# Second-layer gate logits moved from TensorE to VectorE, with the gate weights spread over all partitions in the window PSUM banks

A Trainium2 kernel in raw Bass, reviewed for correctness before it was run.

## The reference

~~~python
import numpy as np
import jax
import jax.numpy as jnp
def _softmax(x, axis=-1):
    return jax.nn.softmax(x, axis=axis)
def _gelu(x):
    return jax.nn.gelu(x, approximate=True)
def _silu(x):
    return jax.nn.silu(x)
def _sigmoid(x):
    return jax.nn.sigmoid(x)
def _layernorm(x, axis=-1, eps=1e-05):
    m = jnp.mean(x, axis=axis, keepdims=True)
    v = jnp.var(x, axis=axis, keepdims=True)
    return (x - m) / jnp.sqrt(v + eps)
def _scatter_add(tgt, idx, src, axis=0):
    return tgt.at[idx].add(src)
def _segment_sum(src, seg, n):
    return jax.ops.segment_sum(src, seg, n)
kernel_name = 'mk_gnn_preln_d1_gnn_r8_7dddfc'
def setup_inputs(seed: int=0):
    np.random.seed(seed)
    _w = jnp.asarray
    def _rec_inputs():
        import jax
        import jax.numpy as jnp
        _gk = jax.random.key(seed)
        x = -0.0003713 + 1 * jax.random.normal(jax.random.fold_in(_gk, 1), (6250, 256), jnp.float32)
        _s = jax.random.randint(jax.random.fold_in(_gk, 2), (50000,), 0, 6250, jnp.int32)
        _d = jax.random.randint(jax.random.fold_in(_gk, 3), (50000,), 0, 6250, jnp.int32)
        _loop = jnp.arange(6250, dtype=jnp.int32)
        src = jnp.concatenate([_s, _d, _loop])
        dst = jnp.concatenate([_d, _s, _loop])
        _o = jnp.argsort(dst, stable=True)
        src = src[_o]
        dst = dst[_o]
        return (x, src, dst)
    x, src, dst = _rec_inputs()
    def _L0_gnn_setup():
        import jax, jax.numpy as jnp
        import numpy as np
        N, E, D, K, L = (6250, 200000, 256, 4, 2)
        TAU = 1.0
        def _scatter_mean(src, row, num_segments):
            sums = jax.ops.segment_sum(src, row, num_segments=num_segments)
            cnt = jax.ops.segment_sum(jnp.ones((src.shape[0],), dtype=src.dtype), row, num_segments=num_segments)
            return sums / jnp.maximum(cnt, 1.0)[:, None]
        key = jax.random.key(seed)
        k1, k2, k3, k4, k5 = jax.random.split(key, 5)
        x = jax.random.normal(k1, (N, D), dtype=jnp.float32)
        edge_index = jax.random.randint(k2, (2, E), 0, N, dtype=jnp.int64)
        lim_w = float(np.sqrt(6.0 / (2 * D + D)))
        W = jax.random.uniform(k3, (L, K, 2 * D, D), minval=-lim_w, maxval=lim_w, dtype=jnp.float32)
        lim_e = float(np.sqrt(1.0 / D))
        envW = jax.random.uniform(k4, (L, D, K), minval=-lim_e, maxval=lim_e, dtype=jnp.float32)
        envb = jax.random.uniform(k5, (L, K), minval=-lim_e, maxval=lim_e, dtype=jnp.float32)
        return {'x': x, 'edge_index': edge_index, 'W': W, 'envW': envW, 'envb': envb}
    _L0_gnn_all = _L0_gnn_setup()
    _L0_gnn_in = {k: v for k, v in _L0_gnn_all.items() if k in ('W', 'envW', 'envb')}
    del _L0_gnn_all
    return {'x': x, 'src': src, 'dst': dst, 'L0_gnn_W': _L0_gnn_in['W'], 'L0_gnn_envW': _L0_gnn_in['envW'], 'L0_gnn_envb': _L0_gnn_in['envb']}
def reference(x, src, dst, L0_gnn_W, L0_gnn_envW, L0_gnn_envb):
    import jax
    import jax.numpy as jnp
    def _L0_gnn_ref(x, edge_index, W, envW, envb):
        import jax, jax.numpy as jnp
        import numpy as np
        N, E, D, K, L = (6250, 200000, 256, 4, 2)
        TAU = 1.0
        def _scatter_mean(src, row, num_segments):
            sums = jax.ops.segment_sum(src, row, num_segments=num_segments)
            cnt = jax.ops.segment_sum(jnp.ones((src.shape[0],), dtype=src.dtype), row, num_segments=num_segments)
            return sums / jnp.maximum(cnt, 1.0)[:, None]
        row, col = (edge_index[0], edge_index[1])
        z = x
        for l in range(L):
            logits = z @ envW[l] + envb[l]
            weights = jax.nn.softmax(logits / TAU, axis=-1)
            agg = _scatter_mean(z[col], row, N)
            combined = jnp.concatenate([agg, z], axis=-1)
            outputs = jnp.einsum('nd,kdo->nko', combined, W[l]) + z[:, None, :]
            z = jnp.einsum('nk,nko->no', weights, outputs)
            z = jax.nn.relu(z)
        return z
    edge_index = jnp.stack([src, dst])
    h = jnp.maximum(_layernorm(x, axis=-1), 0.0)
    x = x + _L0_gnn_ref(h, edge_index, L0_gnn_W, L0_gnn_envW, L0_gnn_envb)
    return x
_drawn_inputs = setup_inputs
def setup_inputs(seed=0):
    import zlib
    import numpy as np
    out = dict(_drawn_inputs(seed))
    spreads = {}
    factors = {'L0_gnn_envb': 4.672}
    for name, (base, spread) in spreads.items():
        noise = np.random.default_rng([zlib.crc32(name.encode()), seed]).standard_normal(out[name].shape)
        drawn = base * np.exp(spread * noise) if base else spread * noise
        out[name] = jnp.asarray(drawn.astype(out[name].dtype))
    for name, factor in factors.items():
        out[name] = (out[name] * factor).astype(out[name].dtype)
    return out
~~~

## The kernel before

This version passed the check below.

Parts that the change does not touch are left out, as marked.

~~~python
from contextlib import ExitStack
import concourse.bass as bass
from concourse import mybir
P = 128
ALU = mybir.AluOpType
ACT = mybir.ActivationFunctionType
AX = mybir.AxisListType
F32 = mybir.dt.float32
BF16 = mybir.dt.bfloat16
F16 = mybir.dt.float16
F32R = mybir.dt.float32r
I32 = mybir.dt.int32
I16 = mybir.dt.int16
U8 = mybir.dt.uint8
LN_EPS = 1e-5
NO_NODE = 1 << 20
FAR = 1 << 14
UT = 2
RU = 12
LOAD = 7
PER_ROUND = 2
DENSE_AT = 1
WIN = 5
PAIRS_IN = (7, 6)
FIRST_GROUPS = 4
LO_BITS = 15
HIGH_BITS = -(1 << 12)
STAGE = 4
def gnn_kernel(nc, x, src, dst, W, envW, envb, out):
    N, D = x.shape
    E = src.shape[0]
    L, K, D2, _ = W.shape
    DC = D // P
    CC = D2 // P
    NB = -(-N // P)
    TAIL = N - (NB - 1) * P
    R = (NB - 1) // (PER_ROUND + 1)
    SPARSE = R * PER_ROUND + 1
    DENSE = R
    R_ALL = (NB - 1) // PER_ROUND
    ORDER = PER_ROUND + 1
    assert SPARSE + DENSE == NB and L == 2 and TAIL < P and DENSE_AT == PER_ROUND - 1
    assert R_ALL * PER_ROUND + 1 == NB
    U = -(-E // (P * UT * RU)) * RU
    TURNS_ALL = U // RU
    TILES = U * UT
    PAIRS = TILES // 2
    STREAM = (NB - 1) * (U - 1) + U
    CH = next(c for c in range(1, 99) if PAIRS % c == 0 and PAIRS // c <= P)
    PR = PAIRS // CH
    assert UT == 2 and RU % 2 == 0 and STREAM < (1 << LO_BITS) and NB * P < FAR < 1 << 15
    XG = -(-NB // LOAD)
    HALF = K * D // 2
    assert PAIRS <= HALF
    WPB = -(-P // WIN)
    WPAIRS = WPB // 2
    WINS = DENSE * WPB
    WC = next(c for c in range(1, 99) if DENSE % c == 0 and WINS // c <= P)
    WP = WINS // WC
    KEYS = NB * WIN
    assert WPB % 2 == 0 and sum(PAIRS_IN) == WPAIRS and len(PAIRS_IN) == PER_ROUND and 2 * KEYS <= 512
    assert WINS <= HALF and E >= P
    DIV = 1024 // WIN + 1
    assert all((b * DIV) >> 10 == b // WIN for b in range(P))
    ROW = 2 * D + 2
    STAGES = -(-NB // STAGE)
    SLOTS = RU * UT
# ... lines 68 to 70 left out
    BP = 0
    DM = NB + 1
    RR = DM + R_ALL + 2
    TT = RR + 1
    PN = TT + 1
    ctx = ExitStack()
    def sb(name, shape, dt=F32):
        return ctx.enter_context(nc.sbuf_tensor(name, shape, dt))
    def psum(name, shape):
        return ctx.enter_context(nc.psum_tensor(name, shape, F32))
    def sem(name):
        return ctx.enter_context(nc.semaphore(name))
# ... lines 83 to 85 left out
    with ctx:
        zp_dram = [nc.dram_tensor(f"zp{l}_dram", (NB * P, 2 * D), F32).ap() for l in range(L)]
        a_dram = nc.dram_tensor("a_dram", (DENSE, P, NB * P), U8).ap()
        src_dram = nc.dram_tensor("src_dram", (P, TILES), I32).ap()
# ... lines 90 to 172 left out
        s_key = [sem(f"keys{i}_ready") for i in range(2)]
        s_keyfree = [sem(f"keys{i}_free") for i in range(2)]
        s_win = [sem(f"window_pair{p}_summed") for p in range(2)]
        s_wfree = [sem(f"window_pair{p}_free") for p in range(2)]
        s_evac = sem("window_pair_moved")
        s_ast = sem("counts_stored")
        s_ald = sem("counts_loaded")
        s_staged = sem("count_stage_filled")
        s_sfree = sem("count_stage_free")
        s_agg = sem("sums_ready")
        s_mean = sem("mean_ready")
        s_zin = sem("z_in_ready")
        s_turnz = sem("z_turned")
        s_turnm = sem("mean_turned")
        s_Tz = sem("turned_z_copied")
        s_Tm = sem("turned_mean_copied")
        s_logit = sem("logits_ready")
        s_lgfree = sem("logits_taken")
        s_nmax = sem("negmax_ready")
        s_ex = sem("exp_ready")
        s_wts = sem("weights_ready")
        s_zs = sem("z_scaled")
        s_half = [sem(f"mix_half{i}_ready") for i in range(2)]
        s_mixfree = [sem(f"mix_half{i}_taken") for i in range(2)]
        s_over = sem("block_over")
        s_hi = sem("z_out_ready")
        s_lo = sem("parts_ready")
        s_hls = sem("z1_parts_stored")
        s_z1 = [sem(f"layer_stored_for_{e}") for e in ("gpsimd", "sync")]
        s_zused = sem("dense_sums_taken")
        s_zkept = sem("rounds_stored")
        s_zload = [sem(f"z1_parts{g}_loaded") for g in range(XG)]
        s_xin = sem("x_block_loaded")
# ... lines 206 to 209 left out
        def ed(name, shape, dt=F32):
            return edge_ctx.enter_context(nc.sbuf_tensor(name, shape, dt))
        def edges(name, dt=F32):
            return ed(name, [PR, CH, 2 * P], dt)[:]
        with edge_ctx:
            src_i = edges("src_i", I32)
# ... lines 216 to 256 left out
            CONSTS = 14
            ROWS_AT, EDGES_AT = 3, 4
# ... lines 259 to 289 left out
            with nc.Block() as block:
# ... lines 291 to 324 left out
                def _(pool):
                    last = CH - 1
                    nc.gpsimd.memset(src_i[:, last, :], 0).then_inc(s_pad, 1)
                    nc.gpsimd.memset(dst_i[:, last, :], NO_NODE).then_inc(s_pad, 1)
                    nc.gpsimd.memset(ident[:], 0.0).then_inc(s_pool0, 1)
                    pool.wait_ge(s_pool0, 1)
                    nc.gpsimd.affine_select(out=ident[:], in_=ident[:], compare_op=ALU.not_equal, fill=1.0, base=0,
# ... lines 332 to 341 left out
                    nc.gpsimd.iota(win_edge[:], pattern=[[P, DENSE], [WIN, WPB]], base=SPARSE * P, channel_multiplier=0,
                                   allow_small_or_imprecise_dtypes=True).then_inc(s_const, 1)
                    count_up(win_base, KEYS, WINS, SPARSE * WPB * KEYS).then_inc(s_const, 1)
                    count_up(all_lo, U - 1, NB, 0).then_inc(s_const, 1)
# ... lines 346 to 359 left out
                def _(dve):
                    def settle(ins):
                        ins.then_inc(s_vec, 1)
                        take(dve, s_vec)
                    def row_stats(g):
                        a, b = xrange(g)
                        dve.wait_ge(s_x[g], 32 if b == NB and b - 1 > a else 16)
                        for t in range(a, b):
                            nc.vector.bn_stats(stats[:, t - a, :], value(t)).then_inc(s_stat, 1)
# ... lines 369 to 371 left out
                    def row_norms(g):
# ... lines 373 to 376 left out
                        nc.vector.scalar_tensor_tensor(out=nbias[:, a:b], in0=mv[:, a:b, 0], scalar=-1.0,
                                                       in1=rstd[:, a:b], op0=ALU.mult,
                                                       op1=ALU.mult).then_inc(s_norm, 1)
                    def take_high(g):
                        a, b = xrange(g)
# ... lines 382 to 437 left out
                    def sum_falls():
# ... lines 439 to 442 left out
                        settle(nc.vector.tensor_tensor(fall[:, :, 0:2], dst_i[:, :, 0:2 * P:P],
                                                       nxt_i[:, :, P - 1:2 * P:P], ALU.is_equal))
                        nc.vector.reduce_sum(falls[:, 1:2], fall[:, :, 0:2], AX.XY).then_inc(s_cmp2, 1)
                    dve.wait_ge(s_src, edge_dmas(0))
                    nc.vector.tensor_copy(src_f, src_i).then_inc(s_srcf, 1)
# ... lines 448 to 475 left out
                def _(act):
                    act.wait_ge(s_const, CONSTS)
                    def roots(g):
                        a, b = xrange(g)
                        act.wait_ge(s_aggr, b)
                        nc.scalar.activation(std[:, a:b], mv[:, a:b, 1], ACT.Sqrt, bias=eps[:, 0:1]).then_inc(s_std, 1)
                    def place_high(g):
                        a, b = xrange(g)
# ... lines 484 to 487 left out
                    for g in range(XG):
                        a, b = xrange(g)
                        act.wait_ge(s_norm, 2 * g + 2)
                        for t in range(a, b):
                            if t == b - 2 and g + 1 < XG:
                                roots(g + 1)
                            nc.scalar.activation(value(t), value(t), ACT.Relu,
                                                 bias=nbias[:, t:t + 1], scale=rstd[:, t:t + 1]).then_inc(s_h, 1)
                        if g:
                            place_high(g - 1)
                    place_high(XG - 1)
                @block.tensor
                def _(pe):
                    pe.wait_ge(s_const, CONSTS)
                    def turn_edges(i):
# ... lines 503 to 506 left out
                        for c in range(CH):
                            mm = pe.transpose(mix_ps[h][:, c * PR:(c + 1) * PR], edges[:, c, h * P:(h + 1) * P],
                                              ident[0:PR, 0:PR])
                        mm.then_inc(s_turned, 1)
                    def of_block(c):
                        return slice(c * WP, (c + 1) * WP)
# ... lines 513 to 521 left out
                    for c in range(WC):
                        mm = pe.matmul(win_ps[1][0:WP, c:c + 1], edge_row[:, of_block(c)], ones_row[:, 0:1], start=True,
                                       stop=True)
                    mm.then_inc(s_thr, 1)
                    for i in range(2, 4):
                        turn_edges(i)
                    pe.wait_ge(s_first, 1)
                    for c in range(WC):
                        pe.matmul(turn_row[:, of_block(c)], first_f[:, c:c + 1], ident[0:WP, 0:WP], start=True, stop=True)
                    for i in range(2):
                        pe.wait_ge(s_winf, i + 1)
                        for c in range(WC):
                            mm = pe.transpose(win_ps[i][:, of_block(c)], win_f[i][:, c, :], ident[0:WP, 0:WP])
                    mm.then_inc(s_wturn, 1)
                    counts = lg_ps[0:1, 0:NB + 2]
                    pe.wait_ge(s_cmp2, CH + 1)
                    for c in range(CH):
                        pe.matmul(counts[:, 0:NB], ones_col[0:PR, :], dst_f[:, c, 0:NB], start=(c == 0),
                                  stop=(c == CH - 1))
                    pe.matmul(counts[:, NB:NB + 2], ones_col[0:PR, :], falls[:], start=True,
                              stop=True).then_inc(s_count, 1)
                    pe.wait_ge(s_moved, 4)
                    pe.wait_ge(s_env, 16 * (L + 1))
                    pe.matmul(mix_ps[0][:, 0:L * K], ones_row, envb_sb[0:1, :, :], start=True,
                              stop=True).then_inc(s_bias, 1)
        main_ctx = ExitStack()
        def mb(name, shape, dt=F32):
            return main_ctx.enter_context(nc.sbuf_tensor(name, shape, dt))
        STRAIGHT, PLACES = 9, 10
        EARLY = 8
        with main_ctx:
            ring = mb("ring", [P, RU, UT, ROW], F32R)
            onehot = mb("onehot", [P, PLACES, UT, P], F32R)
            counts_sb = mb("counts_sb", [P, NB, P], U8)
            win_lo = mb("win_lo", [P, 2 * max(PAIRS_IN), P], BF16)
            win_key = mb("win_key", [P, 2 * max(PAIRS_IN), KEYS], BF16)
            stage = mb("stage", [P, 2, STAGE, P], F32R)
            def rounds_of(eng):
                return eng.value_load(plan[0:1, RR:RR + 1], min_val=R, max_val=R_ALL)
            def turns_of(eng):
                units = eng.value_load(plan[0:1, TT:TT + 1], min_val=2 * RU, max_val=STREAM + RU - 1)
                return nc.s_assert_within(eng.snap(units // RU), 2, -(-STREAM // RU),
                                          skip_runtime_bounds_check_because="units + RU - 1 over RU")
            def sparse_block(eng, r, i):
                return nc.s_assert_within(eng.snap(r * PER_ROUND + i), 0, NB - 1,
                                          skip_runtime_bounds_check_because="rounds * blocks_per_round < NB")
            def block_of(eng, r, dn, k):
                if k <= DENSE_AT:
                    return sparse_block(eng, r, k)
                if k == DENSE_AT + 1:
                    return eng.snap(dn + SPARSE)
                return sparse_block(eng, r, k - 1)
            def dense_no(eng, r):
                return eng.value_load(plan[0:1, bass.ds(r + DM, 1)], min_val=0, max_val=DENSE - 1)
            def units_of(eng, blk):
                packed = eng.value_load(plan[0:1, bass.ds(blk + BP, 1)], min_val=1 << LO_BITS,
# ... lines 578 to 580 left out
                hi = nc.s_assert_within(eng.snap(packed >> LO_BITS), 1, STREAM,
                                        skip_runtime_bounds_check_because="packed so")
                return lo, hi
            def unit_no(u):
                return nc.s_assert_within(u, 0, STREAM - 1,
                                          skip_runtime_bounds_check_because="lo <= unit < hi <= stream")
            GROUP_AT = {2: 0, 0: 1}
            def bank_of(k):
                return 1 if k == DENSE_AT else 0
            PAIR_FROM = [sum(PAIRS_IN[:g]) for g in range(PER_ROUND + 1)]
            def reload_rows(eng, g):
# ... lines 592 to 594 left out
            with nc.Block() as block:
# ... lines 596 to 657 left out
                def _(dve):
                    def settle(ins):
                        ins.then_inc(s_vec, 1)
                        take(dve, s_vec)
                    def make_plan():
# ... lines 663 to 764 left out
                    def look_ahead(blk):
# ... lines 766 to 770 left out
                        settle(nc.vector.tensor_scalar(nodes[:], lo16[:], block_base[:, bass.ds(at, 1)], None,
                                                       ALU.add))
                    def compare_ahead():
                        lo = unit_no(dve.snap(next_lo))
# ... lines 775 to 793 left out
                    def window_keys(dn, g, i):
                        a, b = (0, 2) if i == 0 else (2, PAIRS_IN[g])
                        take(dve, s_keyfree[i])
                        w = nc.s_assert_within(dve.snap(dn * WPB + 2 * (PAIR_FROM[g] + a)), 0, WINS - 2 * (b - a),
                                               skip_runtime_bounds_check_because="windows of one block")
                        n = 2 * (b - a)
                        nc.vector.tensor_tensor(
                            win_lo[:, 2 * a:2 * b, :], lo16[:].unsqueeze(1).to_broadcast([P, n, P]),
                            lo_w[:, bass.ds(w, n)].unsqueeze(2).to_broadcast([P, n, P]), ALU.is_equal)
                        nc.vector.tensor_tensor(
                            win_key[:, 2 * a:2 * b, :], key16[:].unsqueeze(1).to_broadcast([P, n, KEYS]),
                            key_w[:, bass.ds(w, n)].unsqueeze(2).to_broadcast([P, n, KEYS]),
                            ALU.is_equal).then_inc(s_key[i], 1)
                    def keep_z(blk):
                        whole = zp[:, bass.ds(blk, 1), :]
                        nc.vector.tensor_tensor(z_in[:], whole[:, :, 0:D].bitcast(F32),
                                                whole[:, :, D:2 * D].bitcast(F32), ALU.add).then_inc(s_zin, 1)
                    def take_mean(l, blk, bank):
                        take(dve, s_agg)
                        if l == 0:
                            settle(nc.vector.tensor_scalar(cnt[:], agg_ps[:, bank, D:D + 1], 1.0, None, ALU.max))
                            settle(nc.vector.reciprocal(rcnt[:, bass.ds(blk, 1)], cnt[:]))
                        nc.vector.tensor_scalar(mean[:], agg_ps[:, bank, 0:D], rcnt[:, bass.ds(blk, 1)], None,
                                                ALU.mult).then_inc(s_mean, 1)
                    def take_logits(l):
                        take(dve, s_logit)
                        settle(nc.vector.tensor_tensor(logits[:], lg_ps[:, 0:K], bias[:, l * K:(l + 1) * K], ALU.add))
                        dve.sem_inc(s_lgfree, 1)
                        nc.vector.tensor_reduce(negmax[:], logits[:], AX.X, ALU.max, negate=True).then_inc(s_nmax, 1)
                    def take_weights():
                        take(dve, s_ex)
                        settle(nc.vector.reciprocal(rsum[:], ex[:, K:K + 1]))
                        nc.vector.tensor_scalar(wts[:], ex[:], rsum[:, 0:1], None, ALU.mult).then_inc(s_wts, 1)
                    def combine_half(i):
                        take(dve, s_half[i])
                        for k in range(K // 2):
                            ins = nc.vector.scalar_tensor_tensor(
                                out=mix[:], in0=mix_ps[i][:, k * D:(k + 1) * D],
                                scalar=wts[:, i * (K // 2) + k:i * (K // 2) + k + 1], in1=mix[:],
                                op0=ALU.mult, op1=ALU.add)
                            if i and k == K // 2 - 1:
                                ins.then_inc(s_over, 1)
                            else:
                                settle(ins)
                        if i == 0:
                            dve.sem_inc(s_mixfree[0], 1)
                    def result():
                        take(dve, s_over)
                        dve.sem_inc(s_mixfree[1], 1)
                        take(dve, s_xin, 16)
                        take(dve, s_ofree)
                        nc.vector.scalar_tensor_tensor(out=z_out[:], in0=mix[:], scalar=0.0, in1=x_in,
                                                       op0=ALU.max, op1=ALU.add).then_inc(s_res, 1)
                    def split():
                        take(dve, s_hi)
                        settle(nc.vector.tensor_scalar(parts[:, 0:D].bitcast(I32), z_out[:].bitcast(I32), HIGH_BITS,
                                                       None, ALU.bitwise_and))
                        nc.vector.tensor_tensor(parts[:, D:2 * D], z_out[:], parts[:, 0:D],
                                                ALU.subtract).then_inc(s_lo, 1)
                    for l in range(L):
                        first = l == 0
                        zero = dve.snap(rounds * 0)
                        compare_first(sparse_block(dve, zero, 0))
                        for part in range(3):
                            compare_next(sparse_block(dve, zero, 0), part)
                        if not first:
                            dve.wait_ge(s_zload[0], 16)
                        keep_z(0)
                        compare_rest()
                        if first:
                            make_keys()
                            window_keys(zero, 0, 0)
                            window_keys(zero, 0, 1)
                        take_mean(l, sparse_block(dve, zero, 0), 0)
                        look_ahead(sparse_block(dve, zero, 1))
                        compare_ahead()
                        compare_more()
                        if first:
                            window_keys(zero, 1, 0)
                        dve.reg_mov(table_now, zero)
                        with dve.Fori(0, rounds) as r:
                            for k in range(ORDER):
                                take_logits(l)
                                if k == 0:
# ... lines 878 to 885 left out
                                if k == DENSE_AT:
                                    compare_next(following, 1)
                                    compare_next(following, 2)
                                if first and k == 0:
                                    window_keys(dn, 1, 1)
                                elif k == 0:
                                    compare_rest()
                                if k == DENSE_AT + 1:
                                    compare_rest()
                                if first and k:
                                    split()
                                if first and k == PER_ROUND:
                                    window_keys(dn1, 1, 0)
                                if not first and k <= DENSE_AT:
                                    for g in range(0 if k == 0 else FIRST_GROUPS, FIRST_GROUPS if k == 0 else XG):
                                        dve.wait_ge(s_zload[g], 16)
                                take(dve, s_zs)
                                keep_z(block_of(dve, r, dn, k + 1))
                                if first and k == 0:
                                    compare_rest()
                                if first and k == DENSE_AT:
                                    window_keys(dn1, 0, 0)
                                    window_keys(dn1, 0, 1)
                                if k == PER_ROUND:
                                    more = dve.snap(r + 1)
                                    look_ahead(nc.s_assert_within(
                                        dve.snap(more * PER_ROUND + 1), 0, NB,
                                        skip_runtime_bounds_check_because="one past the last block at most"))
                                combine_half(0)
                                take_mean(l, block_of(dve, r, dn, k + 1), bank_of(k))
                                if first and k == DENSE_AT:
                                    dve.sem_inc(s_zused, 1)
                                if k < PER_ROUND and k != DENSE_AT:
                                    compare_first(sparse_block(dve, r, k + 2 if k < DENSE_AT else k + 1))
                                elif k == PER_ROUND:
                                    with dve.If(more < rounds):
                                        compare_ahead()
                                combine_half(1)
                                if k == PER_ROUND:
                                    with dve.If(more < rounds):
                                        compare_more()
                                if not first:
                                    result()
                            if first:
                                split()
                            dve.reg_mov(table_now, dn1)
                        take_logits(l)
                        take_weights()
                        take(dve, s_zs)
                        combine_half(0)
                        combine_half(1)
                        if first:
                            split()
                        else:
                            result()
                @block.scalar
                def _(act):
# ... lines 943 to 946 left out
                    rounds = rounds_of(act)
                    act.sem_inc(s_hls, 16)
                    act.sem_inc(s_out, 16)
                    for p in range(2):
                        act.sem_inc(s_wfree[p], 1)
                    act.sem_inc(s_sfree, 2)
                    def fill_stage(g):
                        take(act, s_sfree)
# ... lines 955 to 957 left out
                    def move_pair(g, j):
                        p = j % 2
                        take(act, s_win[p])
                        if j == 1:
                            act.sem_inc(s_keyfree[0], 1)
                        if j == PAIRS_IN[g] - 1:
                            act.sem_inc(s_keyfree[1], 1)
                        at = 2 * WIN * (PAIR_FROM[g] + j)
# ... lines 966 to 980 left out
                    SHARE = -(-NB // PER_ROUND)
# ... lines 982 to 986 left out
                    def copy_z():
                        take(act, s_turnz)
                        nc.scalar.activation(turned_z[:], turn_ps[:, 0, :, :], ACT.Copy).then_inc(s_Tz, 1)
                    def copy_mean():
                        take(act, s_turnm)
                        nc.scalar.activation(turned_m[:], turn_ps[:, 1, :, :], ACT.Copy).then_inc(s_Tm, 1)
                    def fetch_x(blk):
                        with act.If(blk < NB - 1):
                            whole = nc.s_assert_within(blk, 0, NB - 2,
                                                       skip_runtime_bounds_check_because="just compared")
                            act.dma_start(x_in, x[bass.ds(whole * P, P), :]).then_inc(s_xin, 16)
                        with act.Else():
                            act.dma_start(parts[0:TAIL, 0:D], x[(NB - 1) * P:N, :]).then_inc(s_xin, 16)
# ... lines 1000 to 1003 left out
                    def scale_z(l):
                        take(act, s_wts)
                        nc.scalar.activation(mix[:], z_in[:], ACT.Copy, scale=wts[:, K:K + 1]).then_inc(s_zs, 1)
                        if l == L - 1:
                            take(act, s_out, 16)
# ... lines 1009 to 1015 left out
                    def finish(l, blk):
# ... lines 1017 to 1020 left out
                        else:
                            take(act, s_res)
                            with act.If(blk < NB - 1):
                                whole = nc.s_assert_within(blk, 0, NB - 2,
                                                           skip_runtime_bounds_check_because="just compared")
                                act.dma_start(out[bass.ds(whole * P, P), :], z_out[:]).then_inc(s_out, 16)
                            with act.Else():
                                act.dma_start(out[(NB - 1) * P:N, :], z_out[0:TAIL, :]).then_inc(s_out, 16)
# ... lines 1029 to 1127 left out
                def _(pe):
# ... lines 1129 to 1131 left out
                    def turn_z():
                        take(pe, s_zin)
                        for c in range(DC):
                            mm = pe.transpose(turn_ps[:, 0, c, :], z_in[:, c * P:(c + 1) * P], ident[:])
                        mm.then_inc(s_turnz, 1)
                    def turn_mean():
                        take(pe, s_mean)
                        for c in range(DC):
                            mm = pe.transpose(turn_ps[:, 1, c, :], mean[:, c * P:(c + 1) * P], ident[:])
                        mm.then_inc(s_turnm, 1)
                    def header(blk):
                        lo, hi = units_of(pe, blk)
                        return {"lo": lo, "hi": hi, "n": pe.snap(hi - lo)}
                    def places(head):
                        head["at"] = [pe.snap((head["lo"] + i) % RU) for i in range(PLACES)]
                    def add(l, head, bank, place, at=None, frees="last"):
                        other = at is not None
                        if place:
# ... lines 1150 to 1152 left out
                        for t in range(UT):
# ... lines 1154 to 1157 left out
                            if frees == "last" and t == 0 and place:
                                mm.then_inc(s_free[l], 1)
                            mm = pe.matmul(agg_ps[:, bank, 0:D], onehot[:, place, t, :], rows[:, :, 0:D],
                                           start=False, stop=True, skip_group_check=True)
                        if frees == "own":
                            mm.then_inc(s_free[l], 1)
                        if other:
                            mm.then_inc(s_ohf, 1)
                    def unit(l, head, bank, place):
                        if place == 0 or place % 2:
                            take(pe, s_ohset[(place + 1) // 2])
                        add(l, head, bank, place, frees="own" if place < STRAIGHT - 1 else None)
                    def few_units(l, head, bank):
                        for ready in s_ohset:
                            take(pe, ready)
                        add(l, head, bank, 0)
                        for i in range(1, STRAIGHT - 1):
                            with pe.If(head["n"] > i):
                                add(l, head, bank, i)
                    def more_units(l, head, bank):
                        with pe.If(head["n"] > STRAIGHT):
                            add(l, head, bank, STRAIGHT)
                            with pe.If(head["n"] > PLACES):
                                pe.matmul(agg_ps[:, bank, 2 * P + P:], ident[:], ident[:], start=False, stop=True,
                                          skip_group_check=True).then_inc(s_ohf, 1)
                                with pe.Fori(head["lo"] + PLACES, head["hi"]) as u:
                                    add(l, head, bank, PLACES - 1, pe.snap(unit_no(u) % RU))
                    def group_sum(l, g, bank):
                        take(pe, s_staged)
                        for i in range(min(STAGE, NB - g * STAGE)):
                            c = g * STAGE + i
                            pe.matmul(agg_ps[:, bank, 0:D + 2], stage[:, g % 2, i, :], zp[:, c, D:2 * D + 2],
                                      start=c == 0, stop=True, skip_group_check=True)
                            mm = pe.matmul(agg_ps[:, bank, 0:D], stage[:, g % 2, i, :], zp[:, c, 0:D],
                                           start=False, stop=True, skip_group_check=True)
                        mm.then_inc(s_sfree, 1)
                    def window_pair(j):
                        p = j % 2
                        take(pe, s_wfree[p])
                        if j == 0 or j == 2:
                            take(pe, s_key[j // 2])
                        for v in range(2):
                            mm = pe.matmul(win_ps[p][:, v * KEYS:(v + 1) * KEYS], win_lo[:, 2 * j + v, :],
                                           win_key[:, 2 * j + v, :], start=True, stop=True, skip_group_check=True)
                        mm.then_inc(s_win[p], 1)
                    def logits_of(l):
                        take(pe, s_Tz)
                        take(pe, s_lgfree)
                        for c in range(DC):
                            mm = pe.matmul(lg_ps[:, 0:K], turned_z[:, c, :], envw_sb[:, l, c, :], start=(c == 0),
                                           stop=(c == DC - 1))
                        mm.then_inc(s_logit, 1)
                        pe.wait_ge(s_w[l], 16 * CC)
                    PRODUCTS = [(0, 0, 0), (0, 0, 1), (1, 0, 0), (1, 0, 1), (0, 1, 0), (0, 1, 1), (1, 1, 0), (1, 1, 1)]
                    def product(q):
                        i, what, c = PRODUCTS[q]
                        if what == 0 and c == 0:
                            take(pe, s_mixfree[i])
                        w = w_sb[:, (1 - what) * DC + c, :, :].rearrange("p k o -> p (k o)")
                        mm = pe.matmul(mix_ps[i][:, :], (turned_z, turned_m)[what][:, c, :],
                                       w[:, i * HALF:(i + 1) * HALF], start=what == 0 and c == 0,
                                       stop=what == 1 and c == 1)
                        if what == 1 and c == 1:
                            mm.then_inc(s_half[i], 1)
                        return mm
                    def first_slot(l, r, dn):
                        build = l == 0
# ... lines 1225 to 1294 left out
                    def dense_slot(l, r, dn):
# ... lines 1296 to 1330 left out
                        group_sum(l, 8, bank)
                        group_sum(l, 9, bank)
                        group_sum(l, 10, bank)
                        turn_z()
                        units(6)
                        for g in range(11, STAGES):
                            group_sum(l, g, bank)
                        product(6).then_inc(s_agg, 1)
                        product(7)
                        return head
                    pe.wait_ge(s_ones, 1)
                    for l in range(L):
                        first = l == 0
                        if not first:
                            pe.sem_inc(s_free[l], RU)
                        turn_z()
                        zero = pe.snap(rounds * 0)
                        head = header(sparse_block(pe, zero, 0))
                        places(head)
                        logits_of(l)
                        product(0)
                        product(1)
                        take(pe, s_landed[l])
                        with pe.If(head["n"] >= STRAIGHT):
                            for i in range(STRAIGHT):
                                unit(l, head, 0, i)
                        with pe.Else():
                            few_units(l, head, 0)
                        more_units(l, head, 0)
                        pe.matmul(agg_ps[:, 0, 2 * P + P:], ident[:], ident[:], start=False, stop=True,
                                  skip_group_check=True).then_inc(s_agg, 1)
                        if first:
                            for j in range(PAIRS_IN[0]):
                                window_pair(j)
                        with pe.Fori(0, rounds) as r:
# ... lines 1366 to 1378 left out
_INS = ["x", "src", "dst", "L0_gnn_W", "L0_gnn_envW", "L0_gnn_envb"]
def kernel(**inputs):
# ... lines 1381 to 1385 left out
    for name in _INS:
        a = np.ascontiguousarray(inputs[name])
        arrays[f"in_{name}"] = a
        args.append(nc.dram_tensor(f"in_{name}", a.shape, mybir.dt.from_np(a.dtype), kind="ExternalInput").ap())
    out = nc.dram_tensor("out_x", arrays["in_x"].shape, F32, kind="ExternalOutput").ap()
# ... lines 1391 to 1394 left out
~~~

## The change

In layer 1 the logits no longer go through transpose, copy, matmul and PSUM read before the softmax can begin. The gate weights of that layer are spread once over all partitions by multiplying an all-ones matrix with diagonal matrices, and the result stays in the two `win_ps` banks, which only layer 0 needs for counting. VectorE then forms each block's four dot products straight from `z_in` after `keep_z` has filled it. Layer 0 keeps its old logits path, and scratch space comes from `win_lo` and `mean`.

~~~diff
--- before.py
+++ after.py
@@ -186,8 +186,10 @@
         s_turnm = sem("mean_turned")
         s_Tz = sem("turned_z_copied")
         s_Tm = sem("turned_mean_copied")
         s_logit = sem("logits_ready")
+        s_diag = sem("logit_weights_on_diagonals")
+        s_spread = sem("logit_weights_spread")
         s_lgfree = sem("logits_taken")
         s_nmax = sem("negmax_ready")
         s_ex = sem("exp_ready")
         s_wts = sem("weights_ready")
@@ -555,8 +557,15 @@
             counts_sb = mb("counts_sb", [P, NB, P], U8)
             win_lo = mb("win_lo", [P, 2 * max(PAIRS_IN), P], BF16)
             win_key = mb("win_key", [P, 2 * max(PAIRS_IN), KEYS], BF16)
             stage = mb("stage", [P, 2, STAGE, P], F32R)
+            all_ones = win_lo[:].rearrange("p v n -> p (v n)")[:, 0:2 * P].bitcast(F32)
+            products_out = win_lo[:].rearrange("p v n -> p (v n)")[:, 2 * P:2 * P + 2 * D].bitcast(F32)
+            some = win_lo[:].rearrange("p v n -> p (v n)")[:, 2 * P:2 * P + 2 * (K - 1) * D].bitcast(F32)
+            diagonals = [some[:, k * D:(k + 1) * D] for k in range(K - 1)] + [mean[:]]
+            assert 2 * P + 2 * (K - 1) * D <= 2 * max(PAIRS_IN) * P and K == 4 and K * D // 2 <= 512
+            def logit_weights(k):
+                return win_ps[k // 2][:, (k % 2) * D:(k % 2 + 1) * D]
             def rounds_of(eng):
                 return eng.value_load(plan[0:1, RR:RR + 1], min_val=R, max_val=R_ALL)
             def turns_of(eng):
                 units = eng.value_load(plan[0:1, TT:TT + 1], min_val=2 * RU, max_val=STREAM + RU - 1)
@@ -805,18 +814,38 @@
                             key_w[:, bass.ds(w, n)].unsqueeze(2).to_broadcast([P, n, KEYS]),
                             ALU.is_equal).then_inc(s_key[i], 1)
                     def keep_z(blk):
                         whole = zp[:, bass.ds(blk, 1), :]
-                        nc.vector.tensor_tensor(z_in[:], whole[:, :, 0:D].bitcast(F32),
-                                                whole[:, :, D:2 * D].bitcast(F32), ALU.add).then_inc(s_zin, 1)
+                        settle(nc.vector.tensor_tensor(z_in[:], whole[:, :, 0:D].bitcast(F32),
+                                                       whole[:, :, D:2 * D].bitcast(F32), ALU.add))
+                        dve.sem_inc(s_zin, 1)
                     def take_mean(l, blk, bank):
                         take(dve, s_agg)
                         if l == 0:
                             settle(nc.vector.tensor_scalar(cnt[:], agg_ps[:, bank, D:D + 1], 1.0, None, ALU.max))
                             settle(nc.vector.reciprocal(rcnt[:, bass.ds(blk, 1)], cnt[:]))
                         nc.vector.tensor_scalar(mean[:], agg_ps[:, bank, 0:D], rcnt[:, bass.ds(blk, 1)], None,
                                                 ALU.mult).then_inc(s_mean, 1)
+                    def spread_weights(l):
+                        take(dve, s_keyfree[1])
+                        nc.vector.memset(all_ones, 1.0)
+                        for k in range(K):
+                            for c in range(DC):
+                                ins = nc.vector.tensor_scalar(diagonals[k][:, c * P:(c + 1) * P], ident[:],
+                                                              envw_sb[:, l, c, k:k + 1], None, ALU.mult)
+                        ins.then_inc(s_diag, 1)
+                    def own_logits(l):
+                        dve.wait_ge(s_spread, 1)
+                        for k in range(K):
+                            ins = nc.vector.scalar_tensor_tensor(
+                                out=products_out, in0=z_in[:], scalar=1.0, in1=logit_weights(k),
+                                op0=ALU.mult, op1=ALU.mult, accum_out=logits[:, k:k + 1])
+                        settle(ins)
+                        settle(nc.vector.tensor_tensor(logits[:], logits[:], bias[:, l * K:(l + 1) * K], ALU.add))
+                        nc.vector.tensor_reduce(negmax[:], logits[:], AX.X, ALU.max, negate=True).then_inc(s_nmax, 1)
                     def take_logits(l):
+                        if l:
+                            return
                         take(dve, s_logit)
                         settle(nc.vector.tensor_tensor(logits[:], lg_ps[:, 0:K], bias[:, l * K:(l + 1) * K], ALU.add))
                         dve.sem_inc(s_lgfree, 1)
                         nc.vector.tensor_reduce(negmax[:], logits[:], AX.X, ALU.max, negate=True).then_inc(s_nmax, 1)
@@ -856,10 +885,13 @@
                         compare_first(sparse_block(dve, zero, 0))
                         for part in range(3):
                             compare_next(sparse_block(dve, zero, 0), part)
                         if not first:
+                            spread_weights(l)
                             dve.wait_ge(s_zload[0], 16)
                         keep_z(0)
+                        if not first:
+                            own_logits(l)
                         compare_rest()
                         if first:
                             make_keys()
                             window_keys(zero, 0, 0)
@@ -900,8 +932,10 @@
                                     for g in range(0 if k == 0 else FIRST_GROUPS, FIRST_GROUPS if k == 0 else XG):
                                         dve.wait_ge(s_zload[g], 16)
                                 take(dve, s_zs)
                                 keep_z(block_of(dve, r, dn, k + 1))
+                                if not first and k < PER_ROUND:
+                                    own_logits(l)
                                 if first and k == 0:
                                     compare_rest()
                                 if first and k == DENSE_AT:
                                     window_keys(dn1, 0, 0)
@@ -923,8 +957,10 @@
                                 combine_half(1)
                                 if k == PER_ROUND:
                                     with dve.If(more < rounds):
                                         compare_more()
+                                if not first and k == PER_ROUND:
+                                    own_logits(l)
                                 if not first:
                                     result()
                             if first:
                                 split()
@@ -1199,15 +1235,26 @@
                         for v in range(2):
                             mm = pe.matmul(win_ps[p][:, v * KEYS:(v + 1) * KEYS], win_lo[:, 2 * j + v, :],
                                            win_key[:, 2 * j + v, :], start=True, stop=True, skip_group_check=True)
                         mm.then_inc(s_win[p], 1)
+                    def spread_weights():
+                        for p in range(2):
+                            take(pe, s_wfree[p])
+                        take(pe, s_diag)
+                        for k in range(K):
+                            for c in range(DC):
+                                mm = pe.matmul(logit_weights(k)[:, c * P:(c + 1) * P], all_ones,
+                                               diagonals[k][:, c * P:(c + 1) * P], start=True, stop=True,
+                                               skip_group_check=True)
+                        mm.then_inc(s_spread, 1)
                     def logits_of(l):
                         take(pe, s_Tz)
-                        take(pe, s_lgfree)
-                        for c in range(DC):
-                            mm = pe.matmul(lg_ps[:, 0:K], turned_z[:, c, :], envw_sb[:, l, c, :], start=(c == 0),
-                                           stop=(c == DC - 1))
-                        mm.then_inc(s_logit, 1)
+                        if l == 0:
+                            take(pe, s_lgfree)
+                            for c in range(DC):
+                                mm = pe.matmul(lg_ps[:, 0:K], turned_z[:, c, :], envw_sb[:, l, c, :], start=(c == 0),
+                                               stop=(c == DC - 1))
+                            mm.then_inc(s_logit, 1)
                         pe.wait_ge(s_w[l], 16 * CC)
                     PRODUCTS = [(0, 0, 0), (0, 0, 1), (1, 0, 0), (1, 0, 1), (0, 1, 0), (0, 1, 1), (1, 1, 0), (1, 1, 1)]
                     def product(q):
                         i, what, c = PRODUCTS[q]
@@ -1342,8 +1389,9 @@
                     for l in range(L):
                         first = l == 0
                         if not first:
                             pe.sem_inc(s_free[l], RU)
+                            spread_weights()
                         turn_z()
                         zero = pe.snap(rounds * 0)
                         head = header(sparse_block(pe, zero, 0))
                         places(head)
~~~

## The check

The check is the build for the chip, then a run in the instruction-level simulator with its race detector on. The run must end, and the outputs must be finite and agree with the reference within bounds. The ways it can end:

A. it passes
B. a data race: two accesses to the same memory (SBUF, PSUM or DRAM) that nothing orders, a PSUM bank conflict among them
C. a semaphore race: a wait that different increments can meet, or an increment or clear that is not ordered with a wait and can change what the wait sees
D. deadlock or hang: instructions wait on each other for ever, whether the build finds the cycle, the simulator stops, or the run times out
E. NaN or inf turns up in an output or on the way
F. wrong values: finite, but they differ from the reference by more than the check allows
G. a read of memory that was never written or still holds another tile's data, or an access out of bounds
H. the build refuses the kernel: no space, an operand or instruction that the hardware rules do not allow, or a check of the builder such as low-precision accumulation
I. the chip stops the program with an error

## The review, before the run

**Scratch in `win_lo`.** Its row holds 14·128 = 1792 bf16. `all_ones` takes 256 and three diagonals take 1536, which fills it exactly. The last readers are the window matmuls of layer 0.
- `window_keys` takes `s_keyfree[1]` 1 + 2·rounds times: once before the loop, then at k = 0 and k = 1.
- TensorE runs 1 + 2·rounds groups, and each returns one through `if j == PAIRS_IN[g] - 1`.
- The first take needs a starting credit of one, so exactly one is left, and it comes from the very last group. The new `take(dve, s_keyfree[1])` therefore waits for every window matmul.
- The unread keys that `window_keys(dn1, 1, 0)` leaves behind are VectorE's own writes, with settles in between.

**`mean` as fourth diagonal.** The last reader in layer 0 is `turn_mean`. VectorE has passed `combine_half(0)`, whose `s_half[0]` comes from a later TensorE product. The next writer is `take_mean`, behind `s_agg`, which TensorE raises after the spread matmuls. Safe.

**`win_ps`.** TensorE takes both `s_wfree`. Each starts at one and every pair returns one, so the takes wait for ScalarE's last moves. Nothing writes these banks afterwards; VectorE only reads them. Several `start=True` matmuls into disjoint columns of one bank already occur in `window_pair`. Under the Trainium skill's PSUM page such a start clears written-bits, not data.

The columns used reach 512. The allocation is not shown. If it were 2·KEYS = 490 wide, the build would refuse the slice; the new assert against 512 suggests a full bank.

**`products_out` over diagonal 0.** `own_logits` first does `dve.wait_ge(s_spread, 1)`, so TensorE has finished reading. The semaphore rises once and is never lowered, so the repeated waits are harmless.

**`z_in`.** VectorE now reads its own result, and `keep_z` settles before `dve.sem_inc(s_zin, 1)`. The next overwrite follows `take(dve, s_zs)`. ScalarE must run `copy_z` before exp, because layer 0 depends on that order. So `s_zs` still covers the transposes, even without `s_logit`.

**`logits`, `negmax`, `ex`.** `own_logits` for the next block follows `take_weights` of this block, which took `s_ex`, so the exp has finished reading. `ex` is overwritten only after the new `s_nmax`, by which time `wts` is complete. `wts` itself changes only at the next `take_weights`, after both combines.

**Counts.** In layer 1 there are 1 + 3·rounds calls of `own_logits`, matching the `take_weights` calls and so the exps. `s_logit` and `s_lgfree` are dropped on both sides for l = 1. `s_diag` is +1 and taken once.

**Deadlock.** TensorE waits for `s_diag` where it would previously have waited for `s_zin`. VectorE reaches `spread_weights` after the same compares as before. `own_logits` raises `s_nmax` earlier than the old code and waits on nothing from ScalarE, so no new cycle appears. At k = 2 it sits outside the `If`, so it runs every round.

**Numerics.** Ones times a diagonal gives out[m, n] = envW[n, k], with all other terms 0. The dot product is 256 fp32 terms, with the bias added after. Every operand is written before it is read.

**Least trust.** The run of four `scalar_tensor_tensor` in `own_logits` deserves the least.
- It relies on `accum_out` summing rather than folding with `op1` (mult).
- It rewrites `products_out` four times with no settle. These are writes only, on one in-order queue, and nobody reads that scratch. The `logits` columns are distinct, and the last op is settled before they are read. `window_keys` already lets a later op's increment stand for an earlier op.

The size-changing `bitcast` of bf16 to F32 and the dtype of `envw_sb` as a pointer scalar are smaller build risks. `keep_z` bitcasts its F32R operands, while `envw_sb` is passed bare, which suggests plain F32.

Chances: A 70%, B 8%, C 2%, D 4%, E 1%, F 5%, G 2%, H 7%, I 1%.

Forecast: A

## The result

The version failed with a data race.

~~~text
RaceCondition: Single-core race (core 0)
WRITE(win_lo) without proper synchronization with prior op WRITE(win_lo) which is DVE instruction #1275, but this WRITE is only synchronized with DVE instructions through #1274.
Prior Instruction I-2276 : DVE TensorScalarPtr wait:S[logit_weights_spread]>=1 out=[dt.float32@win_lo_set+128:[[896, 128], [1, 256]], dt.float32@logits_set:[[4, 128], [1, 1]]] in=[dt.float32@z_in_set:[[256, 128], [1, 256]], 1, dt.float32@win0_ps_set:[[512, 128], [1, 256]]] op0=AluOpType.mult reverse0=False op1=AluOpType.mult reverse1=False apply_transpose=False is_tensor_scalar_addr=False is_scalar_tensor_tensor=True is_tensor_tensor_scan=False negate_second_output=False 
Current Instruction I-2277 : DVE TensorScalarPtr out=[dt.float32@win_lo_set+128:[[896, 128], [1, 256]], dt.float32@logits_set+1:[[4, 128], [1, 1]]] in=[dt.float32@z_in_set:[[256, 128], [1, 256]], 1, dt.float32@win0_ps_set+256:[[512, 128], [1, 256]]] op0=AluOpType.mult reverse0=False op1=AluOpType.mult reverse1=False apply_transpose=False is_tensor_scalar_addr=False is_scalar_tensor_tensor=True is_tensor_tensor_scan=False negate_second_output=False 
~~~

## The repair

A later version passed the same check. Against the failing version:

~~~diff
--- before.py
+++ after.py
@@ -553,19 +553,20 @@
         EARLY = 8
         with main_ctx:
             ring = mb("ring", [P, RU, UT, ROW], F32R)
             onehot = mb("onehot", [P, PLACES, UT, P], F32R)
             counts_sb = mb("counts_sb", [P, NB, P], U8)
             win_lo = mb("win_lo", [P, 2 * max(PAIRS_IN), P], BF16)
             win_key = mb("win_key", [P, 2 * max(PAIRS_IN), KEYS], BF16)
             stage = mb("stage", [P, 2, STAGE, P], F32R)
             all_ones = win_lo[:].rearrange("p v n -> p (v n)")[:, 0:2 * P].bitcast(F32)
-            products_out = win_lo[:].rearrange("p v n -> p (v n)")[:, 2 * P:2 * P + 2 * D].bitcast(F32)
+            terms = [win_lo[:].rearrange("p v n -> p (v n)")[:, 2 * i * D:2 * (i + 1) * D].bitcast(F32) for i in range(3)]
+            terms.append(lg_ps[:, 0:D])
             some = win_lo[:].rearrange("p v n -> p (v n)")[:, 2 * P:2 * P + 2 * (K - 1) * D].bitcast(F32)
             diagonals = [some[:, k * D:(k + 1) * D] for k in range(K - 1)] + [mean[:]]
             assert 2 * P + 2 * (K - 1) * D <= 2 * max(PAIRS_IN) * P and K == 4 and K * D // 2 <= 512
             def logit_weights(k):
                 return win_ps[k // 2][:, (k % 2) * D:(k % 2 + 1) * D]
             def rounds_of(eng):
                 return eng.value_load(plan[0:1, RR:RR + 1], min_val=R, max_val=R_ALL)
             def turns_of(eng):
                 units = eng.value_load(plan[0:1, TT:TT + 1], min_val=2 * RU, max_val=STREAM + RU - 1)
@@ -831,19 +832,19 @@
                         for k in range(K):
                             for c in range(DC):
                                 ins = nc.vector.tensor_scalar(diagonals[k][:, c * P:(c + 1) * P], ident[:],
                                                               envw_sb[:, l, c, k:k + 1], None, ALU.mult)
                         ins.then_inc(s_diag, 1)
                     def own_logits(l):
                         dve.wait_ge(s_spread, 1)
                         for k in range(K):
                             ins = nc.vector.scalar_tensor_tensor(
-                                out=products_out, in0=z_in[:], scalar=1.0, in1=logit_weights(k),
+                                out=terms[k], in0=z_in[:], scalar=1.0, in1=logit_weights(k),
                                 op0=ALU.mult, op1=ALU.mult, accum_out=logits[:, k:k + 1])
                         settle(ins)
                         settle(nc.vector.tensor_tensor(logits[:], logits[:], bias[:, l * K:(l + 1) * K], ALU.add))
                         nc.vector.tensor_reduce(negmax[:], logits[:], AX.X, ALU.max, negate=True).then_inc(s_nmax, 1)
                     def take_logits(l):
                         if l:
                             return
                         take(dve, s_logit)
                         settle(nc.vector.tensor_tensor(logits[:], lg_ps[:, 0:K], bias[:, l * K:(l + 1) * K], ALU.add))
~~~

## Why

**The fault.** `own_logits` runs four VectorE operations in a row, and each is given `out=products_out`. Only `accum_out=logits[:, k:k + 1]` and `in1=logit_weights(k)` change with `k`. `settle(ins)` stands after the loop, so it orders the fourth operation against what follows and puts nothing between one operation and the next. The main output is scratch, since the wanted number is the accumulated sum, but it is still written, and each trip writes the same bytes.

**How the message arises.** Both instructions write `win_lo_set+128:[[896, 128], [1, 256]]`. The row of `win_lo` is 14·128 = 1792 bf16, which is 896 fp32. `products_out` starts at bf16 element 2·P = 256, which is fp32 element 128, and is D = 256 wide. So both outputs are `products_out`.

I-2276 reads `win0_ps_set`, writes `logits_set` and carries the wait on `logit_weights_spread`: it is `k = 0`. I-2277 reads `win0_ps_set+256`, writes `logits_set+1` and has no wait: it is `k = 1`. The earlier write is DVE #1275, and the later one is "only synchronized with DVE instructions through #1274". The detector therefore takes no ordering from the shared VectorE queue for these two writes. No wait that covers #1275 stands between them. The same pattern repeats from `k = 1` to 2 and from 2 to 3; the run stopped at the first pair.

**The repair.** `out=terms[k]` gives each operation its own target. The three slices `2 * i * D:2 * (i + 1) * D` are bf16 elements 0:512, 512:1024 and 1024:1536 of 1792. A fourth would end at 2048 and does not fit, so `terms.append(lg_ps[:, 0:D])` supplies it. The four writes of one call no longer overlap, so nothing between them needs ordering. That removes the conflict itself and does not merely hide it from the detector.

The new places are free for these reasons:
- `terms[0]` overlays `all_ones`, and the first three together overlay most of the diagonals. `dve.wait_ge(s_spread, 1)` already places these writes after the last TensorE read, and the spread happens once.
- `lg_ps` is idle in layer 1, because `logits_of` writes it only under `if l == 0` and `take_logits` returns at once. The last layer 0 read of it in `take_logits` is settled.
- From one call to the next, the same `terms[k]` is written again. `settle(ins)` on the fourth operation, unchanged, lies between.

The repair changes only `terms` and the one `out=` argument, and it passes. The spread matmuls, the diagonals in `mean`, the semaphore counts, the `settle` in `keep_z` and the `accum_out` use are the same in both versions, so they have nothing to do with the failure.

A smaller repair would be `settle(ins)` inside the loop over `k`, as `combine_half` does with `mix`. It would cost three more waits per block. Not run.

**Not settled.** The message does not say which of the three call sites of `own_logits` produced the pair; all three expand to the same code.

## On a chip

Probably only the checker objects: no line reads `products_out`, the sums go to separate columns of `logits`, and the last operation is settled before those are used, so the order in which the scratch writes land would not change a result. This rests on the code. The Trainium skill's VectorE page reports stale same-engine reads after writes when no semaphore lies between, but reports no measurement of write after write, and no chip run is shown.

## The review in hindsight

The review named the exact place and the exact cause, then chose another letter. It put the four `scalar_tensor_tensor` operations under least trust and noted that they rewrite `products_out` "four times with no settle". It closed the point with "These are writes only, on one in-order queue, and nobody reads that scratch."

That argues that the values cannot go wrong. The check asks something else: whether two accesses to the same memory are ordered. The step assumed, without checking, that one engine's queue order counts as ordering for the race detector.

The supporting precedent did not fit either. In `window_keys` one increment stands for two operations, but those write different tensors, `win_lo` and `win_key`. The closer precedent is `combine_half`, which writes `mix` repeatedly and calls `settle(ins)` between its steps. The change itself also turns the add in `keep_z` into a settled one, for a dependency that stays on VectorE. Both show that VectorE in these steps does not rely on queue order for bytes it has just written; in both the later operation also reads those bytes, so neither is a bare write after write.

The other closures agree with the evidence. The message prints a row of 512 for `win0_ps_set`, so the doubt about the bank's width is gone, and the repaired version passes with the spread, the counts and the `accum_out` unchanged.

## What to carry to other kernels

In a kernel with hand-placed semaphores, list every output of every instruction, including outputs that are thrown away. Two VectorE writes to the same bytes with no wait between them were a race to this detector, even though nobody reads the bytes; TensorE's accumulating matmuls in the same kernel pass with no wait between them. When a reduction with `accum_out` runs in a loop, check that each trip has its own scratch output, as in the passing version, or a wait on the trip before, and that a later reuse of the scratch is ordered too. An increment after the loop, with a wait on it, orders what comes later, not the trips among themselves.
